# Layer norm, state-space scan and top-2 expert MLP on one core

A Trainium2 kernel in raw Bass, and a series of changes to it. Each change is traced through the code, then its result is given.

The kernel normalizes token tiles four at a time (a quad), computes router logits and step sizes, runs a convolved two-head state-space scan, and sends each token to two experts through rows sorted in DRAM. The sync engine issues most loads and stores, gpsimd scatters rows, the scalar engine does activations and PSUM copies, the vector engine does elementwise work, and the tensor engine does transposes and matmuls. Most long loops are written with `rolled`, which unrolls a head and a remainder in Python and emits a `Fori` between them. Buffers alternate between two or four copies, and phases reuse work space behind waits such as `take_over_b`. Order between engines comes from semaphores; inside the loops most thresholds are counted from the quad or block index.

## The inputs

The reference program's inputs, by name, type and shape:

~~~text
L0_attn_u: float32 [2, 2048, 128]
L0_attn_in_proj_w: float32 [642, 128]
L0_attn_conv_w: float32 [384, 1, 4]
L0_attn_conv_b: float32 [384]
L0_attn_dt_bias: float32 [2]
L0_attn_A_log: float32 [2]
L0_attn_D_param: float32 [2]
L0_attn_norm_w: float32 [256]
L0_attn_out_proj_w: float32 [128, 256]
L0_ffn_gate_w: float32 [8, 128]
L0_ffn_w1: float32 [8, 341, 128]
L0_ffn_w2: float32 [8, 341, 128]
L0_ffn_w3: float32 [8, 128, 341]
~~~

## The kernel

This version passes the check below. Parts that the changes do not touch are left out, as marked.

~~~python
from contextlib import ExitStack
import concourse.bass as bass
from concourse import mybir
F32 = mybir.dt.float32
U32 = mybir.dt.uint32
I32 = mybir.dt.int32
ALU = mybir.AluOpType
ACT = mybir.ActivationFunctionType
AX = mybir.AxisListType
P = 128
LN_EPS = 1e-5
RMS_EPS = 1e-5
DECAY_FLOOR = -104.0
TOP_K = 2
OOB = 65535
def rolled(eng, n, head, tail, unroll, body):
    first = -(-head // unroll)
    last = (n - tail) // unroll
    for s in range(first * unroll):
        body(s // unroll, s % unroll)
    with eng.Fori(first, last, 1) as g:
        for u in range(unroll):
            body(g, u)
    for s in range(last * unroll, n):
        body(s // unroll, s % unroll)
def fixed(i):
    return isinstance(i, int)
def from_(i, k):
    return not fixed(i) or i >= k
def before(i, n):
    return not fixed(i) or i < n
def build(nc, u, in_projT, conv_w, conv_b, dt_bias, A_log, D_param, norm_w, out_projT, gateT, w1T, w2T, w3T, out):
    BATCH, SEQ, D = u.shape
    N = BATCH * SEQ
    TILES = N // P
    Q = 4
    KC = Q // BATCH
    QUADS = TILES // Q
    E, HID = w1T.shape[1], w1T.shape[2]
    DI = norm_w.shape[0] * norm_w.shape[1]
    HEADS = dt_bias.shape[0]
    CONV = conv_b.shape[0] * conv_b.shape[1]
    TAPS = conv_w.shape[2]
    DS = (CONV - DI) // 2
    CT = CONV // P
    HALO = TAPS - 1
    W = Q * P
    SL_ = KC * P
    NL = E + HEADS
    HC = -(-HID // P)
    BLOCKS = (N * TOP_K) // P + E
    ROW = D + 2
    assert D == P and HEADS == 2 and DI == HEADS * P and DS == 64 and BLOCKS % 4 == 0 and CT == 3
    with ExitStack() as ctx:
        def sb(name, shape, dt=F32):
            return ctx.enter_context(nc.sbuf_tensor(name, shape, dt))
        def sem(name):
            return ctx.enter_context(nc.semaphore(name))
        def sems(name, n):
            return [sem(f"{name}{k}") for k in range(n)]
        sorted_rows = nc.dram_tensor("sorted_rows", [BLOCKS * P, ROW], F32, kind="Internal").ap()
        slot_rows = nc.dram_tensor("slot_rows", [N * TOP_K, D], F32, kind="Internal").ap()
        ecum_rows = nc.dram_tensor("ecum_rows", [TILES * HEADS, P], F32, kind="Internal").ap()
# ... lines 64 to 72 left out
        block_edge = sb("block_edge", [P, TILES])
        block_no = sb("block_no", [1, BLOCKS])
        w_in = sb("w_in", [P, 2 * DI + 2 * DS + HEADS])
        w_small = sb("w_small", [P, NL])
# ... lines 77 to 87 left out
        acc = sb("acc", [P, TILES, D])
        xnT = sb("xnT", [P, TILES * P])
        rows = sb("rows", [P, TOP_K, TILES, ROW])
        dest = sb("dest", [P, TOP_K, TILES], U32)
        dt_all = sb("dt_all", [P, TILES, HEADS])
        a_all = sb("a_all", [P, TILES, HEADS])
        w_end = sb("w_end", [P, TILES, HEADS])
        e_tot = sb("e_tot", [P, TILES])
        expert_off = sb("expert_off", [1, 2, BLOCKS], I32)
        state = [[sb(f"state{b}{k}", [P, P]) for k in range(2)] for b in range(BATCH)]
        WORK = 23 * 1024
# ... lines 99 to 122 left out
        FILL = 8
        fill = carve([FILL, ROW])
        lg = carve([TILES, NL])
        V = [carve([TILES, E]) for _ in range(4)]
        VT = [carve([E, TILES]) for _ in range(5)]
# ... lines 128 to 130 left out
        en = [carve([E]) for _ in range(6)]
        be = carve([BLOCKS, E])
        bn = carve([BLOCKS])
        sp_ = [carve([TILES, HEADS]) for _ in range(8)]
        ecum = carve([TILES, HEADS])
# ... lines 136 to 160 left out
        amT = [carve([HC * P]) for _ in range(2)]
        yo = [carve([D]) for _ in range(4)]
        ys = [carve([Q, TOP_K, D]) for _ in range(2)]
        res = [carve([Q, D]) for _ in range(2)]
        bank = [ctx.enter_context(nc.psum_tensor(f"bank{k}", [P, 512], F32)) for k in range(8)]
# ... lines 166 to 170 left out
        f_meta = sem("fill_meta")
        f_out = sem("list_filled")
        s_zero = sem("states_zeroed")
        w3_zero = sem("w3_zeroed")
        x_in = sems("x_in", 2)
        a_stats, a_mv, a_ve, a_rstd, a_nb, a_norm, a_row, a_tr, a_cpT, a_cpTs, a_lg = (
            sem(n) for n in ("ln_stats", "ln_mean_var", "ln_ve", "ln_rstd", "ln_bias", "ln_normed", "ln_rows",
                             "ln_transposed", "xnT_ready", "xnTs_ready", "logits_ready"))
# ... lines 179 to 193 left out
        r_ecS = sem("ecum_copied")
        r_ecD = sem("ecum_stored")
        r_wo = sem("w_out_ready")
        sc_in = sem("rows_scattered")
        p_pre, p_z, p_T, p_G, p_D, p_st, p_y, p_O = (
            sem(n) for n in ("conv_in_projected", "z_projected", "x_transposed", "bc_product", "decay_sums",
# ... lines 200 to 204 left out
                             "mT_ready", "ce_ready", "state_ready", "y_skip_added", "y_gated", "mean_square_ready",
                             "mamba_added", "aU_ready"))
        g_rms = sem("rms_ready")
        e_in = sems("ecum_in", 2)
        c_in = sems("c_copied", 2)
        m_in = sems("block_in", 4)
        m_pad = sem("pad_zeroed")
        m_T, m_h1, m_h2, m_ta, m_o = (sem(n) for n in ("rows_transposed", "h1_ready", "h2_ready",
                                                       "act_transposed", "expert_out_ready"))
        m_xg, m_s, m_a, m_aT, m_yo = (sem(n) for n in ("rowsT_ready", "silu_ready", "act_ready", "actT_ready",
                                                       "expert_rows_ready"))
        m_out = sems("expert_rows_out", 4)
        y_in = sems("slots_in", 2)
        f_sum, f_res = sem("slots_summed"), sem("result_ready")
        o_out = sems("result_out", 2)
        block = ctx.enter_context(nc.Block())
        def tiles_view(dram):
            return dram.rearrange("b (i k p) d -> i p b k d", k=KC, p=P)
        u_v, out_v = tiles_view(u), tiles_view(out)
        slots_v = slot_rows.rearrange("(b i k p s) d -> i p b k (s d)", b=BATCH, k=KC, p=P, s=TOP_K)
        ecum_v = ecum_rows.rearrange("(i m h) t -> i h m t", m=Q, h=HEADS)
        sorted_v = sorted_rows.rearrange("(n p) r -> n p r", p=P)
        def quad(t, i):
            return t[:, bass.ds(Q * i, Q)]
        def take_over_b(eng):
            eng.wait_ge(a_row, TOP_K * QUADS)
            eng.wait_ge(f_out, 16 * BLOCKS // FILL)
            eng.wait_ge(r_ecD, 16)
        @block.sync
        def _(sp):
            def load_x(g, w):
                i = 2 * g + w
                if from_(i, 2):
                    sp.wait_ge(a_stats, i - 1)
                for b in range(BATCH):
                    sp.dma_start(acc[:, bass.ds(Q * i + KC * b, KC), :],
                                 u_v[i][:, b]).then_inc(x_in[w], 16)
                if fixed(i) and i == 1:
                    small_weights()
            def small_weights():
                sp.dma_start(w_small[:, 0:E], gateT).then_inc(wts, 16)
                sp.dma_start(w_small[:, E:NL], in_projT[:, 2 * DI + 2 * DS:]).then_inc(wts, 16)
                sp.dma_start(b_dt[:, :], dt_bias.partition_broadcast(P)).then_inc(wts, 16)
                sp.dma_start(a_log[:, :], A_log.partition_broadcast(P)).then_inc(wts, 16)
                sp.dma_start(d_skip[:, :], D_param.partition_broadcast(P)).then_inc(wts, 16)
                sp.dma_start(w_norm[:, :], norm_w).then_inc(wts, 16)
                sp.dma_start(b_conv[:, :], conv_b).then_inc(wts, 16)
                sp.dma_start(w_conv[:, :, :], conv_w).then_inc(wts, 16)
                sp.dma_start(w_out[:, :, :], out_projT.rearrange("(h p) d -> p h d", p=P)).then_inc(wts, 16)
                sp.dma_start(w_in[:, :], in_projT).then_inc(wts, 16)
            rolled(sp, QUADS, 2, 0, 2, load_x)
            v12 = w12[:, :].rearrange("p (e two h) -> p e two h", e=E, two=2)
            sp.dma_start(v12[:, :, 0, :], w1T).then_inc(wts_moe, 16)
            sp.dma_start(v12[:, :, 1, :], w2T).then_inc(wts_moe, 16)
            sp.wait_ge(w3_zero, 1)
            for k in range(HC):
                m = min(P, HID - k * P)
                sp.dma_start(w3v[0:m, :, k, :], w3T[k * P:k * P + m]).then_inc(wts_moe, 16)
            sp.wait_ge(r_ecS, 1)
            sp.dma_start(ecum_rows, ecT[0:TILES * HEADS, :]).then_inc(r_ecD, 16)
            take_over_b(sp)
            def feed(g, w):
                i = 2 * g + w
                if from_(i, 2):
                    sp.wait_ge(v_ce, i - 1)
                src = ecum_v[i]
                for h in range(HEADS):
                    sp.dma_start(ebc[w][DS * h:DS * h + DS],
                                 src[h].partition_broadcast(DS)).then_inc(e_in[w], 16)
                sp.wait_ge(s_xs, 3 * i + 3)
                if from_(i, 2):
                    sp.wait_ge(p_G, i - 1)
                for h in range(HEADS):
                    sp.dma_start(cd[w][DS * h:DS * h + DS, :], bcT[w][DS:2 * DS, :]).then_inc(c_in[w], 16)
            rolled(sp, QUADS, 2, 0, 2, feed)
            sp.wait_ge(sc_in, 16 * TOP_K * TILES)
            sp.wait_ge(v_out, QUADS)
            sp.wait_ge(p_O, QUADS)
            def load_block(g, w):
                if from_(g, 1):
                    sp.wait_ge(m_out[w], 16 * g)
                j = 4 * g + w
                sp.dma_start(xin[w], sorted_v[j]).then_inc(m_in[w], 16)
            rolled(sp, BLOCKS, 4, 0, 4, load_block)
            for w in range(4):
                sp.wait_ge(m_out[w], 16 * (BLOCKS // 4))
            def store(g, w):
                i = 2 * g + w
                sp.wait_ge(f_res, i + 1)
                for b in range(BATCH):
                    sp.dma_start(out_v[i][:, b], res[w][:, KC * b:KC * b + KC, :]).then_inc(o_out[w], 16)
            def fetch(g, w):
                i = 2 * g + w
                if from_(i, 2):
                    sp.wait_ge(f_sum, i - 1)
                for b in range(BATCH):
                    sp.dma_start(ys[w][:, KC * b:KC * b + KC].rearrange("p k s d -> p k (s d)"),
                                 slots_v[i][:, b]).then_inc(y_in[w], 16)
                if from_(i, 2):
                    store(g - 1, w)
            rolled(sp, QUADS, 2, 0, 2, fetch)
            for w in range(2):
                store(QUADS // 2 - 1, w)
# ... lines 308 to 310 left out
        def _(gp):
            def tri(t, pattern, cm, op):
                gp.affine_select(out=t[:, :], in_=t[:, :], compare_op=op, fill=0.0, base=0,
                                 pattern=[[pattern, P]], channel_multiplier=cm).then_inc(c_done, 1)
# ... lines 315 to 329 left out
            gp.iota(block_edge[:, :], [[P, TILES]], base=0, channel_multiplier=0,
                    allow_small_or_imprecise_dtypes=True).then_inc(c_done, 1)
            gp.iota(block_no[:, :], [[1, BLOCKS]], base=0, channel_multiplier=0,
                    allow_small_or_imprecise_dtypes=True).then_inc(c_done, 1)
            for s in range(TOP_K):
                for b in range(BATCH):
                    gp.iota(rows[:, s].bitcast(U32).rearrange("p (i b k) r -> p b i k r", b=BATCH, k=KC)
                            [:, b, :, :, D + 1],
                            [[TOP_K * KC * P, QUADS], [TOP_K * P, KC]], base=TOP_K * SEQ * b + s,
                            channel_multiplier=TOP_K).then_inc(c_done, 1)
            def ln(g, w):
                i = 2 * g + w
# ... lines 342 to 351 left out
                if from_(i, 1):
                    v = 1 - w
                    gp.wait_ge(a_norm, i)
                    gp.wait_ge(c_done, 11 + TOP_K * BATCH)
                    for s in range(TOP_K):
                        gp.tensor_copy(quad(rows[:, s], i - 1)[:, :, 0:D], xn[v]).then_inc(a_row, 1)
            gp.wait_ge(c_done, 11 + TOP_K * BATCH)
            rolled(gp, QUADS + 1, 2, 1, 2, ln)
            gp.wait_ge(f_out, 16 * BLOCKS // FILL)
            gp.wait_ge(r_dest, 1)
            gp.wait_ge(a_row, TOP_K * QUADS)
            def scatter(i):
                for s in range(TOP_K):
                    for m in range(Q):
                        r = Q * i + m
                        gp.indirect_dma_start(
                            out=sorted_rows, out_offset=bass.IndirectOffsetOnAxis(ap=dest[:, s, r:r + 1], axis=0),
                            in_=rows[:, s, r, :], in_offset=None).then_inc(sc_in, 16)
            for i in range(QUADS):
                scatter(i)
                gp.wait_ge(v_ms, i + 1)
                if i >= 2:
                    gp.wait_ge(v_out, i - 1)
                gp.tensor_tensor(rms[i % 2], ms[i % 2], neg_half[:, :], ALU.pow).then_inc(g_rms, 1)
            bound = gp.to_reg(N * TOP_K - 1)
            def put(g, w):
                gp.wait_ge(m_yo, 4 * g + w + 1)
                gp.wait_ge(m_in[w], 16 * (g + 1))
                gp.indirect_dma_start(
                    out=slot_rows, out_offset=bass.IndirectOffsetOnAxis(ap=xin[w][:, D + 1:D + 2].bitcast(U32), axis=0),
                    in_=yo[w], in_offset=None, bounds_check=bound, oob_is_err=False).then_inc(m_out[w], 16)
            for j in range(BLOCKS):
                put(j // 4, j % 4)
        @block.scalar
        def _(act):
            act.wait_ge(f_set, 1)
            act.wait_ge(f_meta, 1)
            fv = sorted_rows.rearrange("(p c q) r -> c p (q r)", p=P, q=FILL)
            for c in range(BLOCKS // FILL):
                act.dma_start(fv[c], fill.rearrange("p q r -> p (q r)")).then_inc(f_out, 16)
            def norm(g, w):
                i = 2 * g + w
                if from_(i, 1):
                    act.wait_ge(a_tr, i)
                    act.activation(xnT[:, bass.ds(W * (i - 1), W)], bank[1 - w][:, :], ACT.Copy).then_inc(a_cpT, 1)
                if before(i, QUADS):
                    act.wait_ge(a_nb, i + 1)
                    if from_(i, 2):
                        act.wait_ge(a_tr, i - 1)
                        act.wait_ge(a_row, TOP_K * (i - 1))
                    for m in range(Q):
                        n = act.activation(xn[w][:, m, :], acc[:, Q * i + m, :],
                                           ACT.Identity, bias=nbias[w][:, m:m + 1], scale=rstd[w][:, m:m + 1])
                    n.then_inc(a_norm, 1)
            rolled(act, QUADS + 1, 2, 1, 2, norm)
            act.wait_ge(wts, 160)
            act.activation(neg_a[:, :], a_log[:, :], ACT.Exp).then_inc(r_na, 1)
            act.wait_ge(r_d, 1)
            act.activation(ex_top, tn[2], ACT.Exp).then_inc(r_ex, 1)
            act.wait_ge(r_abs, 1)
            act.activation(sp_[2], sp_[1], ACT.Exp, scale=-1.0).then_inc(r_exp, 1)
            act.wait_ge(r_cum, 1)
            C2 = TILES * HEADS
            act.activation(ecum.rearrange("p r h -> p (r h)"), bank[3][:, 0:C2], ACT.Exp).then_inc(r_ecum, 1)
            act.activation(w_end[:, :, :].rearrange("p r h -> p (r h)"), bank[3][:, C2:2 * C2], ACT.Exp)
            for h in range(HEADS):
                t = act.activation(e_tot[DS * h:DS * h + DS, :],
                                   bank[3][DS * h:DS * h + DS, 2 * C2 + h:3 * C2:HEADS], ACT.Exp)
            t.then_inc(r_tot, 1)
            take_over_b(act)
            def scan(g, w):
                i = 2 * g + w
                q, v = i - 1, 1 - w
                if from_(i, 1) and before(i, QUADS + 1):
                    for h in range(HEADS):
                        act.wait_ge(p_D, HEADS * q + h + 1)
                        if from_(i, 2):
                            act.wait_ge(v_mT, HEADS * (q - 1) + h + 1)
                        act.activation(ed[h], bank[4 if h == 0 else 7][:, :], ACT.Exp).then_inc(s_ed, 1)
                if before(i, QUADS):
                    for s in range(CT):
                        act.wait_ge(p_pre, CT * i + s + 1)
                        if from_(i, 1):
                            act.wait_ge(v_halo, i)
                        act.activation(pre[w][:, s, :, HALO:],
                                       bank[s % 2][:, :].rearrange("p (b t) -> p b t", b=BATCH),
                                       ACT.Copy).then_inc(s_pre, 1)
                    for h in range(HEADS):
                        act.wait_ge(p_z, HEADS * i + h + 1)
                        if from_(i, 2):
                            act.wait_ge(v_yg, HEADS * (i - 1))
                        act.activation(zs[w][:, h, :], bank[1 - h][:, :], ACT.Silu).then_inc(s_z, 1)
                    for s in range(CT):
                        act.wait_ge(v_conv, CT * i + s + 1)
                        if from_(i, 2):
                            act.wait_ge(p_T, CT * (i - 1))
                            act.wait_ge(p_G, i - 1)
                            act.wait_ge(v_yg, HEADS * (i - 1))
                            act.wait_ge(v_ce, i - 1)
                        act.activation(xT[w][:, s, :] if s < HEADS else bcT[w], conv[:, s, :], ACT.Silu,
                                       bias=b_conv[:, s:s + 1]).then_inc(s_xs, 1)
                if from_(i, 1) and before(i, QUADS + 1):
                    for h in range(HEADS):
                        act.wait_ge(v_yg, HEADS * q + h + 1)
                        if from_(i, 2):
                            act.wait_ge(p_O, q)
                        act.activation(sq[:, h, :], yg[:, h, :], ACT.Square).then_inc(s_sq, 1)
            rolled(act, QUADS + 1, 2, 1, 2, scan)
            def evac_rows(i, w):
                v = w % 2
                act.wait_ge(m_T, i + 1)
                if from_(i, 2):
                    act.wait_ge(m_h2, i - 1)
                act.activation(xg[v], bank[4 + v][:, 0:P], ACT.Copy).then_inc(m_xg, 1)
            act.wait_ge(v_out, QUADS)
            act.wait_ge(p_O, QUADS)
            evac_rows(0, 0)
            def moe(g, w):
                j = 4 * g + w
                v = w % 2
                if before(j, BLOCKS):
                    act.wait_ge(m_h1, j + 1)
                    if from_(j, 2):
                        act.wait_ge(m_a, j - 1)
                    act.activation(s1[v][:, 0:HID], bank[v][:, 0:HID], ACT.Silu).then_inc(m_s, 1)
                if from_(j, 2):
                    o = (w - 2) % 4
                    act.wait_ge(m_o, j - 1)
                    if from_(j, 6):
                        act.wait_ge(m_out[o], 16 * (g if w >= 2 else g - 1))
                    act.activation(yo[o], bank[7][:, 0:D], ACT.Copy).then_inc(m_yo, 1)
                if before(j + 1, BLOCKS):
                    evac_rows(j + 1, w + 1)
            rolled(act, BLOCKS + 2, 6, 3, 4, moe)
        @block.vector
        def _(ve_):
            link_n = [0]
            def link(ins):
                link_n[0] += 1
                ins.then_inc(v_link, 1)
                ve_.wait_ge(v_link, link_n[0])
# ... lines 493 to 499 left out
            def ln(g, w):
# ... lines 501 to 506 left out
                if from_(i, 1):
                    ve_.wait_ge(a_tr, i)
                    if from_(i, 3):
                        ve_.wait_ge(a_lg, i - 2)
                    ve_.wait_ge(a_cpT, i)
                    if from_(i, 2) and before(i, QUADS):
                        ve_.wait_ge(a_nb, i - 1)
                    if before(i, QUADS):
                        ve_.wait_ge(a_stats, i + 1)
                    ve_.tensor_copy(xnTs[1 - w], bank[1 - w][:, :]).then_inc(a_cpTs, 1)
                else:
                    ve_.wait_ge(a_stats, i + 1)
                if before(i, QUADS):
                    for m in range(Q):
                        s = ve_.bn_aggr(mean_var[w][:, m, :], stats[w][:, m, :])
                    s.then_inc(a_mv, 1)
            rolled(ve_, QUADS + 1, 4, 1, 2, ln)
            def wide(t, n, width):
                return t.unsqueeze(2).to_broadcast([P, n, width])
            def mid(t, n, width):
                return t.unsqueeze(1).to_broadcast([P, n, width])
            ve_.wait_ge(c_done, 11 + TOP_K * BATCH)
            ve_.wait_ge(a_lg, QUADS)
            link(ve_.tensor_copy(lg.rearrange("p r n -> p (r n)"), bank[2][:, 0:TILES * NL]))
            logits = lg[:, :, 0:E]
            for s in range(TOP_K):
                src = logits if s == 0 else V[3]
                link(ve_.tensor_reduce(tn[s], src, AX.X, ALU.max))
                link(ve_.tensor_tensor(V[0], src, wide(tn[s], TILES, E), ALU.is_equal))
# ... lines 536 to 544 left out
            ve_.wait_ge(r_ex, 1)
            link(ve_.tensor_scalar(tn[4], ex_top, 1.0, None, ALU.add))
            link(ve_.reciprocal(tn[5], tn[4]))
            ve_.tensor_copy(rows[:, 0, :, D], tn[5])
# ... lines 549 to 567 left out
            link(ve_.tensor_tensor(VT[2].rearrange(flat), VT[2].rearrange(flat), bank[0][:, 0:E * TILES], ALU.add))
            for s in range(TOP_K):
                link(ve_.tensor_tensor(V[s], hot[s], VT[2].rearrange("p e r -> p r e"), ALU.mult))
                link(ve_.tensor_reduce(tn[s], V[s], AX.X, ALU.add))
                d = ve_.tensor_copy(dest[:, s, :], tn[s])
            d.then_inc(r_dest, 1)
            link(ve_.tensor_tensor(be[0:1], block_no[:, :].unsqueeze(2).to_broadcast([1, BLOCKS, E]),
                                   en[4][0:1].unsqueeze(1).to_broadcast([1, BLOCKS, E]), ALU.is_ge))
            link(ve_.tensor_reduce(bn[0:1], be[0:1], AX.X, ALU.add))
            link(ve_.tensor_scalar(bn[0:1], bn[0:1], float(E - 1), None, ALU.min))
            ve_.tensor_scalar(expert_off[:, 0, :], bn[0:1], float(2 * HID), None, ALU.mult)
            ve_.tensor_scalar(expert_off[:, 1, :], bn[0:1], float(HC * D), None, ALU.mult).then_inc(r_off, 1)
            ve_.wait_ge(wts, 160)
            link(ve_.tensor_tensor(sp_[0], lg[:, :, E:NL], mid(b_dt[:, :], TILES, HEADS), ALU.add))
            ve_.scalar_tensor_tensor(out=sp_[1], in0=sp_[0], scalar=-1.0, in1=sp_[0],
                                     op0=ALU.mult, op1=ALU.max).then_inc(r_abs, 1)
            ve_.wait_ge(r_na, 1)
            link(ve_.tensor_scalar(neg_a[:, :], neg_a[:, :], -1.0, None, ALU.mult))
            for h in range(HEADS):
                link(ve_.tensor_scalar(w_out[:, h, :], w_out[:, h, :], w_norm[:, h:h + 1], None, ALU.mult))
            ve_.wait_ge(r_exp, 1)
            link(ve_.tensor_scalar(sp_[3], sp_[2], 2.0, None, ALU.add))
            link(ve_.reciprocal(sp_[4], sp_[3]))
            link(ve_.tensor_tensor(sp_[3], sp_[2], sp_[4], ALU.mult))
            link(ve_.tensor_tensor(sp_[4], sp_[3], sp_[3], ALU.mult))
            link(ve_.tensor_scalar(sp_[5], sp_[4], 1.0 / 15, None, ALU.mult))
            for c in (13, 11, 9, 7, 5, 3):
                link(ve_.scalar_tensor_tensor(out=sp_[5], in0=sp_[5], scalar=1.0 / c, in1=sp_[4],
                                              op0=ALU.add, op1=ALU.mult))
            link(ve_.scalar_tensor_tensor(out=sp_[6], in0=sp_[5], scalar=1.0, in1=sp_[3], op0=ALU.add, op1=ALU.mult))
            link(ve_.tensor_scalar(sp_[7], sp_[0], 0.0, None, ALU.max))
            link(ve_.scalar_tensor_tensor(out=dt_all[:, :, :], in0=sp_[6], scalar=2.0, in1=sp_[7],
                                          op0=ALU.mult, op1=ALU.add))
            link(ve_.tensor_tensor(sp_[1], dt_all[:, :, :], mid(neg_a[:, :], TILES, HEADS), ALU.mult))
            ve_.tensor_scalar(a_all[:, :, :], sp_[1], DECAY_FLOOR, None, ALU.max).then_inc(r_a, 1)
            ve_.wait_ge(r_ecT, 1)
            ve_.tensor_copy(ecT[0:TILES * HEADS, :], bank[2][0:TILES * HEADS, 0:P]).then_inc(r_ecS, 1)
            ve_.wait_ge(r_a, 1)
            ve_.wait_ge(r_tot, 1)
            take_over_b(ve_)
            for w in range(2):
                h0 = ve_.memset(pre[w][:, :, :, 0:HALO].rearrange("p s b t -> p (s b) t"), 0.0)
            h0.then_inc(v_halo, 1)
            def make_aU(i):
                for h in range(HEADS):
                    if from_(i, 1):
                        ve_.wait_ge(p_D, HEADS * i)
                    ve_.tensor_tensor(aU[:, h, :].rearrange("p (m t) -> p m t", m=Q), mid(upper[:, :], Q, P),
                                      quad(a_all, i)[:, :, h].unsqueeze(2).to_broadcast([P, Q, P]),
                                      ALU.mult).then_inc(v_aU, 1)
            def scan(g, w):
                i = 2 * g + w
                q, v = i - 1, 1 - w
                has_q = from_(i, 1) and before(i, QUADS + 1)
                has_o = from_(i, 2)
                if has_q:
                    for h in range(HEADS):
                        ve_.wait_ge(p_T, CT * q + h + 1)
                        if from_(i, 3):
                            ve_.wait_ge(p_y, KC * (q - 1))
                        ve_.tensor_tensor(xdt[v][:, :, h, :], bank[2 + h][:, :].rearrange("p (m t) -> p m t", m=Q),
                                          quad(dt_all, q)[:, :, h].unsqueeze(2).to_broadcast([P, Q, P]),
                                          ALU.mult).then_inc(v_xdt, 1)
                    ve_.wait_ge(p_T, CT * q + 3)
# ... lines 632 to 650 left out
                def state_step(k):
                    if k == 0:
                        ve_.wait_ge(p_st, q + 1)
                        if from_(i, 2):
                            ve_.wait_ge(p_y, KC * q)
                            ve_.wait_ge(v_S, KC * q)
                        else:
                            ve_.wait_ge(s_zero, 1)
                    else:
                        ve_.wait_ge(p_y, KC * q + 1)
                        ve_.wait_ge(v_S, KC * q + 1)
                    for b in range(BATCH):
                        m = KC * b + k
                        s = ve_.scalar_tensor_tensor(
                            out=state[b][1 - k][:, :], in0=state[b][k][:, :],
                            scalar=e_tot[:, bass.ds(Q * q + m, 1)], in1=bank[7][:, P * m:P * m + P],
                            op0=ALU.mult, op1=ALU.add)
                    s.then_inc(v_S, 1)
# ... lines 669 to 675 left out
                if before(i, QUADS):
# ... lines 677 to 682 left out
                    for k in range(TAPS):
                        for s in range(CT):
                            o = conv[:, s, :].rearrange("p (b t) -> p b t", b=BATCH)
                            x = pre[w][:, s, :, k:k + SL_]
                            if k == 0:
                                ve_.wait_ge(s_pre, CT * i + s + 1)
                                if from_(i, 1):
                                    ve_.wait_ge(s_xs, CT * (i - 1) + s + 1)
                                c = ve_.tensor_scalar(o, x, w_conv[:, s, 0:1], None, ALU.mult)
                            else:
                                ve_.wait_ge(v_tap, (TAPS - 1) * CT * i + (k - 1) * CT + s + 1)
                                c = ve_.scalar_tensor_tensor(out=o, in0=x, scalar=w_conv[:, s, k:k + 1], in1=o,
                                                             op0=ALU.mult, op1=ALU.add)
                            c.then_inc(v_tap if k < TAPS - 1 else v_conv, 1)
                if has_q:
                    state_step(1)
# ... lines 699 to 717 left out
                if before(i, QUADS):
                    make_aU(i)
            rolled(ve_, QUADS + 2, 4, 2, 2, scan)
            ve_.wait_ge(p_O, QUADS)
            for v in range(2):
                z = ve_.memset(am[v][:, HID:], 0.0)
            z.then_inc(m_pad, 1)
            def moe(g, w):
                j = 4 * g + w
                v = w % 2
                if from_(j, 1) and before(j, BLOCKS + 1):
                    ve_.wait_ge(m_ta, j)
                    if from_(j, 3):
                        ve_.wait_ge(m_o, j - 2)
                    ve_.tensor_copy(amT[1 - v], bank[6][:, 0:HC * P]).then_inc(m_aT, 1)
                if before(j, BLOCKS):
                    ve_.wait_ge(m_h2, j + 1)
                    ve_.wait_ge(m_s, j + 1)
                    if from_(j, 2):
                        ve_.wait_ge(m_ta, j - 1)
                    ve_.scalar_tensor_tensor(out=am[v][:, 0:HID], in0=bank[2 + v][:, 0:HID],
                                             scalar=xin[w][:, D:D + 1], in1=s1[v][:, 0:HID],
                                             op0=ALU.mult, op1=ALU.mult).then_inc(m_a, 1)
            rolled(ve_, BLOCKS + 1, 3, 1, 4, moe)
            ve_.wait_ge(m_yo, BLOCKS)
            for w in range(4):
                ve_.wait_ge(m_out[w], 16 * (BLOCKS // 4))
            def combine(g, w):
                i = 2 * g + w
                ve_.wait_ge(y_in[w], 16 * BATCH * (g + 1))
                if from_(i, 2):
                    ve_.wait_ge(o_out[w], 16 * BATCH * g)
                ve_.tensor_tensor(res[w], ys[w][:, :, 0, :], ys[w][:, :, 1, :], ALU.add).then_inc(f_sum, 1)
                ve_.wait_ge(f_sum, i + 1)
                ve_.tensor_tensor(res[w], res[w], quad(acc, i), ALU.add).then_inc(f_res, 1)
            rolled(ve_, QUADS, 2, 0, 2, combine)
        @block.tensor
        def _(pe):
            pe.wait_ge(c_done, 11 + TOP_K * BATCH)
            pe.wait_ge(wts, 160)
            def ln(g, w):
                i = 2 * g + w
                if before(i, QUADS):
                    pe.wait_ge(a_norm, i + 1)
                    if from_(i, 2):
                        pe.wait_ge(a_cpT, i - 1)
                        pe.wait_ge(a_cpTs, i - 1)
                    for m in range(Q):
                        t = pe.transpose(bank[w][:, P * m:P * m + P], xn[w][:, m, :], ident[:, :])
                    t.then_inc(a_tr, 1)
                if from_(i, 1):
                    pe.wait_ge(a_cpTs, i)
                    for m in range(Q):
                        t = pe.matmul(bank[2][:, bass.ds(NL * (Q * (i - 1) + m), NL)], xnTs[1 - w][:, P * m:P * m + P],
                                      w_small[:, :], start=True, stop=True)
                    t.then_inc(a_lg, 1)
            rolled(pe, QUADS + 1, 2, 1, 2, ln)
            pe.wait_ge(r_mask, 1)
            mask = VT[0].rearrange("p e r -> p (e r)")
# ... lines 777 to 788 left out
            def scan(g, w):
# ... lines 790 to 792 left out
                if has_q:
                    for h in range(HEADS):
# ... lines 795 to 797 left out
                        if from_(i, 2) and h == 1:
                            pe.wait_ge(v_S, KC * q)
                        pe.matmul(bank[4 if h == 0 else 7][:, :], after[:, :], aU[:, h, :],
                                  start=True, stop=True).then_inc(p_D, 1)
                if before(i, QUADS):
                    x = xnT[:, bass.ds(W * i, W)]
                    for s in range(CT):
                        if s == 0 and from_(i, 1):
# ... lines 806 to 816 left out
                if has_q:
                    for h in range(HEADS):
                        pe.wait_ge(s_xs, CT * q + h + 1)
                        if from_(i, 2):
                            pe.wait_ge(v_bw if h == 0 else v_gT, q)
                        for m in range(Q):
                            t = pe.transpose(bank[2 + h][:, P * m:P * m + P], xT[v][:, h, P * m:P * m + P], ident[:, :])
# ... lines 824 to 885 left out
            def turn_rows(g, w):
                j = 4 * g + w
                v = w % 2
                pe.wait_ge(m_in[w], 16 * (g + 1))
                if from_(j, 2):
                    pe.wait_ge(m_xg, j - 1)
                pe.transpose(bank[4 + v][:, 0:P], xin[w][:, 0:D], ident[:, :]).then_inc(m_T, 1)
# ... lines 893 to 926 left out
def kernel(**inputs):
# ... lines 928 to 949 left out
    for name, x in laid.items():
        x = np.ascontiguousarray(x)
        arrays["in_" + name] = x
        args.append(nc.dram_tensor("in_" + name, x.shape, mybir.dt.from_np(x.dtype), kind="ExternalInput").ap())
    out = nc.dram_tensor("out_0", laid["u"].shape, F32, kind="ExternalOutput").ap()
# ... lines 955 to 958 left out
~~~

## The check

Each version is built for the chip and then run in the instruction-level simulator with its race detector on. The run must end, and the outputs must be finite and agree with the reference within bounds. A version can fail by a data race (a PSUM bank conflict among them), a semaphore race, a deadlock, NaN or inf, wrong values, a read of memory that it has not written, or a refusal by the build. The simulator fills memory that was never written with NaN and refuses most reads of bytes that still belong to an earlier tile.

## Change 1, to the kernel above

~~~diff
--- before.py
+++ after.py
@@ -226,10 +226,6 @@
         sorted_v = sorted_rows.rearrange("(n p) r -> n p r", p=P)
         def quad(t, i):
             return t[:, bass.ds(Q * i, Q)]
-        def take_over_b(eng):
-            eng.wait_ge(a_row, TOP_K * QUADS)
-            eng.wait_ge(f_out, 16 * BLOCKS // FILL)
-            eng.wait_ge(r_ecD, 16)
         @block.sync
         def _(sp):
             def load_x(g, w):
@@ -262,11 +258,12 @@
                 sp.dma_start(w3v[0:m, :, k, :], w3T[k * P:k * P + m]).then_inc(wts_moe, 16)
             sp.wait_ge(r_ecS, 1)
             sp.dma_start(ecum_rows, ecT[0:TILES * HEADS, :]).then_inc(r_ecD, 16)
-            take_over_b(sp)
             def feed(g, w):
                 i = 2 * g + w
                 if from_(i, 2):
                     sp.wait_ge(v_ce, i - 1)
+                else:
+                    sp.wait_ge(r_ecD, 16)
                 src = ecum_v[i]
                 for h in range(HEADS):
                     sp.dma_start(ebc[w][DS * h:DS * h + DS],
@@ -380,8 +377,7 @@
                 gp.indirect_dma_start(
                     out=slot_rows, out_offset=bass.IndirectOffsetOnAxis(ap=xin[w][:, D + 1:D + 2].bitcast(U32), axis=0),
                     in_=yo[w], in_offset=None, bounds_check=bound, oob_is_err=False).then_inc(m_out[w], 16)
-            for j in range(BLOCKS):
-                put(j // 4, j % 4)
+            rolled(gp, BLOCKS, 4, 0, 4, put)
         @block.scalar
         def _(act):
             act.wait_ge(f_set, 1)
@@ -391,9 +387,6 @@
                 act.dma_start(fv[c], fill.rearrange("p q r -> p (q r)")).then_inc(f_out, 16)
             def norm(g, w):
                 i = 2 * g + w
-                if from_(i, 1):
-                    act.wait_ge(a_tr, i)
-                    act.activation(xnT[:, bass.ds(W * (i - 1), W)], bank[1 - w][:, :], ACT.Copy).then_inc(a_cpT, 1)
                 if before(i, QUADS):
                     act.wait_ge(a_nb, i + 1)
                     if from_(i, 2):
@@ -403,6 +396,9 @@
                         n = act.activation(xn[w][:, m, :], acc[:, Q * i + m, :],
                                            ACT.Identity, bias=nbias[w][:, m:m + 1], scale=rstd[w][:, m:m + 1])
                     n.then_inc(a_norm, 1)
+                if from_(i, 1):
+                    act.wait_ge(a_tr, i)
+                    act.activation(xnT[:, bass.ds(W * (i - 1), W)], bank[1 - w][:, :], ACT.Copy).then_inc(a_cpT, 1)
             rolled(act, QUADS + 1, 2, 1, 2, norm)
             act.wait_ge(wts, 160)
             act.activation(neg_a[:, :], a_log[:, :], ACT.Exp).then_inc(r_na, 1)
@@ -418,7 +414,6 @@
                 t = act.activation(e_tot[DS * h:DS * h + DS, :],
                                    bank[3][DS * h:DS * h + DS, 2 * C2 + h:3 * C2:HEADS], ACT.Exp)
             t.then_inc(r_tot, 1)
-            take_over_b(act)
             def scan(g, w):
                 i = 2 * g + w
                 q, v = i - 1, 1 - w
@@ -604,7 +599,8 @@
             ve_.tensor_copy(ecT[0:TILES * HEADS, :], bank[2][0:TILES * HEADS, 0:P]).then_inc(r_ecS, 1)
             ve_.wait_ge(r_a, 1)
             ve_.wait_ge(r_tot, 1)
-            take_over_b(ve_)
+            ve_.wait_ge(r_ecD, 16)
+            ve_.wait_ge(r_wo, 1)
             for w in range(2):
                 h0 = ve_.memset(pre[w][:, :, :, 0:HALO].rearrange("p s b t -> p (s b) t"), 0.0)
             h0.then_inc(v_halo, 1)
~~~

The change removes `take_over_b` from three engines, leaving `r_ecD` waits in `feed` and `r_ecD` and `r_wo` waits on the vector engine, rolls `put`, and moves the `xnT` copy in `norm` behind the normalization. Two things are to be checked: whether earlier readers of the shared bytes finish before each engine reuses them, and whether `a_nb` can reach `i + 1` before `norm` posts the `i`-th `a_cpT`.

The reuse lines stand behind the layer-norm loops. On the scalar engine `scan` follows `rolled(act, QUADS + 1, 2, 1, 2, norm)`, and on the vector engine the `r_ecD` and `r_wo` waits follow its `ln` loop. The sync engine's `feed` follows `r_ecS`, which the vector engine raises after that same loop. On these engines no byte that `take_over_b` guarded is reused until those loops finish, so the second place is met first.

At `i` = 1, `norm` now waits for `a_nb` at 2 before the activation that raises `a_cpT` to 1. The bias and scale of quad 1 derive from its `mean_var`, written by `bn_aggr` and counted by `a_mv`. In the vector engine's `ln` at `i` = 1, `ve_.wait_ge(a_cpT, i)` stands ahead of that `bn_aggr`.

So the scalar engine waits for quad 1's bias, the bias needs the `bn_aggr` that raises `a_mv` to 2, the vector engine waits for `a_cpT` at 1, and that count lies behind the scalar engine's wait. The tensor engine, having transposed quad 0, needs `a_norm` at 2 and stops as well. `a_cpT` stays at 0.

Verdict: it deadlocks.

Result: the version deadlocked.

~~~text
DeadlockException: Deadlock detected!
simulate(): machine quiescent with 38 timeline(s) still parked — deadlock:
  core 0 I-1262: parked on SemWait { wait: SyncWait { sync_type: semaphore, id: 119, ant_name: Some("xnT_ready"), wait_mode: sem_ge_imm, wait_value: Some(1), wait_reg: None }, receive_overhead_ns: 11 }
  core 0 I-2454: parked on DeviceAcquire { device: Engine { engine: PE, component: WAIT_STAGE }, role: OTHER, parts: DeviceParts { mask: 65535, mode: 0 } }
  core 0 I-2454: parked on SemWait { wait: SyncWait { sync_type: semaphore, id: 116, ant_name: Some("ln_normed"), wait_mode: sem_ge_imm, wait_value: Some(2), wait_reg: None }, receive_overhead_ns: 29 }
  core 0 I-2455: parked on DeviceAcquire { device: Engine { engine: PE, component: WAIT_STAGE }, role: OTHER, parts: DeviceParts { mask: 65535, mode: 0 } }
[cut]
~~~

## Change 2, to the kernel above

~~~diff
--- before.py
+++ after.py
@@ -267,6 +267,8 @@
                 i = 2 * g + w
                 if from_(i, 2):
                     sp.wait_ge(v_ce, i - 1)
+                else:
+                    sp.wait_ge(r_ecD, 16)
                 src = ecum_v[i]
                 for h in range(HEADS):
                     sp.dma_start(ebc[w][DS * h:DS * h + DS],
@@ -380,8 +382,7 @@
                 gp.indirect_dma_start(
                     out=slot_rows, out_offset=bass.IndirectOffsetOnAxis(ap=xin[w][:, D + 1:D + 2].bitcast(U32), axis=0),
                     in_=yo[w], in_offset=None, bounds_check=bound, oob_is_err=False).then_inc(m_out[w], 16)
-            for j in range(BLOCKS):
-                put(j // 4, j % 4)
+            rolled(gp, BLOCKS, 4, 0, 4, put)
         @block.scalar
         def _(act):
             act.wait_ge(f_set, 1)
~~~

The change adds a wait on `r_ecD` to the first two calls of `feed` and issues `put` from a `rolled` loop of four blocks per trip instead of an unrolled Python loop. Two things are to be checked: whether `r_ecD` reaches 16 without needing anything that follows the new wait on the sync engine, and whether `bound` and the `m_yo` and `m_in` thresholds are right on every trip of the loop.

`r_ecD` gets its 16 from one DMA, `sp.dma_start(ecum_rows, ecT[0:TILES * HEADS, :])`, which the sync engine issues ahead of every `feed`. The wait in front of that store is for `r_ecS`, raised by the vector engine's copy into `ecT` before its own `take_over_b`. The remaining `take_over_b(sp)` already holds the sync engine until `r_ecD` is 16. The `else` branch runs only for the integer indices 0 and 1, since `from_` is true inside the `Fori`, so the new wait finds its count already there.

`bound` is set once on gpsimd before the loop, and `put` only reads it, so each trip compares with `N * TOP_K - 1`. `rolled(gp, BLOCKS, 4, 0, 4, put)` emits `g` = 0 in Python and loops `g` from 1 to `BLOCKS // 4 - 1`, covering each block once and in order. `m_yo` rises by one per block, so `4 * g + w + 1` names block `4 * g + w`.

`m_in[w]` rises by 16 per load, and load `g` waits for `m_out[w]` at `16 * g`, so `16 * (g + 1)` means that block's rows have landed.

Verdict: it passes the check.

Result: the version passed the check.

## Change 3, on top of change 2

~~~diff
--- before.py
+++ after.py
@@ -267,8 +267,6 @@
                 i = 2 * g + w
                 if from_(i, 2):
                     sp.wait_ge(v_ce, i - 1)
-                else:
-                    sp.wait_ge(r_ecD, 16)
                 src = ecum_v[i]
                 for h in range(HEADS):
                     sp.dma_start(ebc[w][DS * h:DS * h + DS],
~~~

The change deletes the wait on `r_ecD` from the first two calls of `feed`, and `take_over_b(sp)` remains ahead of the `rolled` call that issues them. Two things are to be checked: whether the store to `ecum_rows` has landed before any `feed` reads it through `ecum_v`, and whether any earlier users of the bytes under `ebc` and `cd` have finished before the first two calls write there.

The store to `ecum_rows` is one DMA that adds 16 to `r_ecD`. Behind it stands `take_over_b(sp)`, whose third line is `eng.wait_ge(r_ecD, 16)`, and only then comes `rolled(sp, QUADS, 2, 0, 2, feed)`. In the Trainium skill, the page "DMA: Bandwidth & Descriptors" says that semaphore waits happen on the issuing sequencer before dispatch and that the full 16 means all data landed. Every read through `ecum_v` is issued after that point, so it finds the stored rows.

The deleted wait named `r_ecD` alone, so it counted none of the other users of the work space. For those, `take_over_b(sp)` waits for `a_row` at `TOP_K * QUADS`. Gpsimd's `ln` raises it `TOP_K` times for each of `QUADS` quads, so all copies out of `xn` are done. It also waits for `f_out` at `16 * BLOCKS // FILL`, which is 16 for each of the `BLOCKS // FILL` stores from `fill`. The read of `ecT` is covered by `r_ecD`.

Both `ebc` and `cd` are first written behind these three lines, and `cd` also behind `s_xs` at 3.

Verdict: it passes the check.

Result: the version passed the check.
